# A change to a kernel

A Trainium2 kernel in raw Bass. Each change is traced through the code before it is run; then its result is given, and at the end why.

## The inputs

From the reference program:

~~~python
kernel_name = 'mk_decoder_postln_d1_seqx_r8_3fd1f5'
~~~

The reference program's inputs, by name, type and shape:

~~~text
x: float32 [16, 128, 128]
ctx_1024: float32 [16, 128, 128]
L0_attn_w_qkv: float32 [384, 128]
L0_attn_w_out: float32 [128, 128]
L0_attn_b_out: float32 [128]
L0_xattn_Wq: float32 [128, 8]
L0_xattn_bq: float32 [8]
L0_xattn_Wout: float32 [128, 128]
L0_xattn_bout: float32 [128]
L0_ffn_Wg: float32 [128, 8]
L0_ffn_bg: float32 [8]
L0_ffn_W1: float32 [8, 128, 256]
L0_ffn_b1: float32 [8, 256]
L0_ffn_W2: float32 [8, 256, 128]
L0_ffn_b2: float32 [8, 128]
L0_ffn_gamma: float32 [128]
L0_ffn_beta: float32 [128]
~~~

## The kernel

This version passes the check below. Parts that the changes do not touch are left out, as marked.

~~~python
from contextlib import ExitStack
import concourse.bass as bass
import numpy as np
from concourse import mybir
ALU = mybir.AluOpType
ACT = mybir.ActivationFunctionType
AX_X = mybir.AxisListType.X
F32 = mybir.dt.float32
BF16 = mybir.dt.bfloat16
F32R = mybir.dt.float32r
U32 = mybir.dt.uint32
P = 128
B = 16
S = P
D = P
H, HD = 16, 8
SCALE = HD ** -0.5
QUAD = 4
WIDE = 32
SLOT = 64
# ... lines 21 to 23 left out
STACK = K_AT + H * SLOT
XC = 8
NF = S // 2 + 1
TOPK = int(2 * np.log(256))
E, FF = 8, 256
CH = FF // P
NCH = E * CH
G = 4
# ... lines 32 to 35 left out
QKV = 3 * D + 2 * XC
DEEP = 4
Q_AHEAD = 13
HALF = GT // 2
LOADS = ((0, 1), (1, 4), (4, 8), (8, 12), (12, 16))
# ... lines 41 to 66 left out
def table_columns():
    at, cols = 0, {}
    for name, t in constant_tables().items():
        cols[name] = (at, at + t.shape[1])
# ... lines 71 to 76 left out
def build_program(nc, a, out):
    with ExitStack() as ctx:
        def sb(name, shape, dt=F32):
            return ctx.enter_context(nc.sbuf_tensor(name, shape, dt))
        def sem(name):
            return ctx.enter_context(nc.semaphore(name))
        score_pair = ctx.enter_context(nc.psum_tensor("score_pair", [P, 1024], F32))
        scoreT_pair = ctx.enter_context(nc.psum_tensor("scoreT_pair", [P, 1024], F32))
        bank = [score_pair[:, 0:512], score_pair[:, 512:1024], scoreT_pair[:, 0:512], scoreT_pair[:, 512:1024]]
        bank += [ctx.enter_context(nc.psum_tensor(f"bank{i}", [P, 512], F32)) for i in range(4, 8)]
        qkv_bank, turn_bank, pv_bank, out_bank = bank[4:8]
        later_bank = [bank[i] for i in (0, 1, 0, 1, 2, 3, 0, 1, 2, 3, 0, 1, 2, 3, 0, 1)]
        def hidden_bank(g, c):
# ... lines 90 to 101 stand in the diff
            return table[0:p, cols[name][0]:cols[name][1]]
        ident = tab("ident")
        ident16 = sb("ident16", [P, P], BF16)
        head_ones = sb("head_ones", [P, QUAD * WIDE])
        wqkv = sb("wqkv", [P, 3 * D + XC])
        wo = sb("wo", [P, D + XC])
        xwq = sb("xwq", [P, XC])
# ... lines 109 to 111 left out
        bq_row = sb("bq_row", [1, XC])
        constant_row = sb("constant_row", [1, NF])
        small_b = sb("small_b", [P, 2 * XC])
        xbq = small_b[:, XC:2 * XC]
# ... lines 116 to 128 left out
        xT, cT = (early[:, i * B * S:(i + 1) * B * S].rearrange("p (n s) -> p n s", n=B) for i in range(2))
        prob = [early[:, i * B * S:(i + 1) * B * S].rearrange("p (i j s) -> p i j s", i=QUAD, j=QUAD) for i in range(2, 4)]
        x_ext = sb("x_ext", [P, B, D + 2 * XC])
# ... lines 132 to 142 left out
        qkv_all = sb("qkv_all", [P, B, QKV])
# ... lines 144 to 193 left out
        vk_all = x_ext[:, :, D + XC:D + 2 * XC]
# ... lines 195 to 205 left out
        res = bass.AP(qkv_all, 0, [[B * QKV, P], [GT * D, G], [D, GT], [1, D]])
        names = """attn_w cross_w cross_b small_tables first_ident late_tables proj_w bout_in rows_ready w1_in late_w b2_blocks ident_cast apart cleared ones_ready q_tr q_T v_cleared b2_clear
            mean_ready col_mean flat_w turned turned_kept folded fold_w fold_b
# ... lines 209 to 215 stand in the diff
            hidden hT_ready experts summed added gate_split last_yn last_z last_res b2_high b2_low gate_w_high gate_w_low stored
            y3_stats y3_aggr ve3_ready rs3_ready yn_ready z_ready z_stats z_aggr ve4_ready rs4_ready
            res_ready nmax_ready z_mean z_square last_sd1 last_rs1 first_sd2 first_rs2 second_res third_res last_sd last_rs first_x_out""".split()
# ... lines 219 to 239 left out
        def load(eng, i):
            first, end = LOADS[i]
# ... lines 242 to 366 left out
        def rope_products(eng, n):
            eng.wait_ge(s["qkv_kept"], n + 1)
            wait(eng, s["qk_rot"], n)
            cosines = tab("rope_cos").unsqueeze(1).broadcast_to([P, 2 * H, HD])
            eng.tensor_tensor(rot[:, 0, :].rearrange("p (h d) -> p h d", d=HD), qkv_all[:, n, 0:2 * D].rearrange("p (h d) -> p h d", d=HD),
                              cosines, ALU.mult).then_inc(s["rope_prod"], 1)
            pairs = qkv_all[:, n, 0:2 * D].rearrange("p (h a d) -> p h a d", a=2, d=HD // 2)
            turned = rot[:, 1, :].rearrange("p (h a d) -> p h a d", a=2, d=HD // 2)
            for a in range(2):
                sines = tab("rope_sin")[:, a * (HD // 2):(a + 1) * (HD // 2)].unsqueeze(1).broadcast_to([P, 2 * H, HD // 2])
                eng.tensor_tensor(turned[:, :, a, :], pairs[:, :, 1 - a, :], sines, ALU.mult).then_inc(s["rope_prod"], 1)
        def rope_sum(eng, n):
            eng.wait_ge(s["rope_prod"], 3 * n + 3)
            wait(eng, s["hi"], n)
            wait(eng, s["rest_ready"], n)
            eng.tensor_tensor(qk[:, :], rot[:, 0, :], rot[:, 1, :], ALU.add).then_inc(s["qk_rot"], 1)
        def remainder(eng, n):
            eng.wait_ge(s["hi"], n + 1)
            wait(eng, s["lo"], n)
            wait(eng, s["mid_copy"], n)
            eng.tensor_tensor(heads(rest[:, :]), heads(qk[:, :]), piece(n, 2 * HD, 0), ALU.subtract)\
                .then_inc(s["rest_ready"], 1)
        def third_piece(eng, n):
            eng.wait_ge(s["rest_ready"], n + 1)
            eng.wait_ge(s["mid"], n + 1)
            eng.tensor_tensor(piece(n, HD, 4 * HD), heads(rest[:, :]), piece(n, 0, 3 * HD),
                               ALU.subtract).then_inc(s["lo"], 1)
        def pieces_of_maxima(eng, n):
            eng.wait_ge(s["maxed"], 2 * (n + 1))
            wait(eng, s["m_tr"], n)
            rows = rowmax[:, :].rearrange("p (u a j) -> p u a j", u=2, a=2)
            eng.tensor_copy(maxima_columns(0), rows).then_inc(s["max_rows"], 1)
            eng.wait_ge(s["max_rows"], 2 * n + 1)
            eng.tensor_tensor(maxima_columns(1), rows, maxima_columns(0), ALU.subtract).then_inc(s["max_rows"], 1)
        def normal_rows(eng, n):
            eng.wait_ge(s["rs1_ready"], n + 1)
            eng.tensor_scalar(x1_all[:, n, :], y1[n % DEEP][:, :], mv1[n % DEEP][:, 0:1], rs1[n % DEEP][:, :],
                              ALU.subtract, ALU.mult).then_inc(s["x1_ready"], 1)
        @block.gpsimd
        def _(pool):
# ... lines 407 to 419 left out
            def inverse_deviation(n):
                pool.wait_ge(s["y1_aggr"], n + 1)
                wait(pool, s["rs1_ready"], n)
                pool.tensor_tensor(ve1[:, :], mv1[n % DEEP][:, 1:2], tab("eps")[:, 0:1], ALU.add).then_inc(s["ve1_ready"], 1)
                pool.wait_ge(s["ve1_ready"], n + 1)
                wait(pool, s["x1_ready"], n - DEEP + 1)
                pool.tensor_tensor(rs1[n % DEEP][:, :], ve1[:, :], tab("minus_half")[:, 0:1], ALU.pow)\
                    .then_inc(s["rs1_ready"], 1)
            def pad_v(n):
                if n == 0:
                    pool.wait_ge(s["v_cleared"], 2)
                pool.wait_ge(s["qkv_kept"], n + 1)
                wait(pool, s["pv"], n - 1)
                dst = bass.AP(v_pad[n % 2], 0,
                              [[QUAD * QUAD * WIDE, P], [QUAD * WIDE, QUAD], [WIDE + HD, QUAD], [1, HD]])
                pool.tensor_copy(dst, qkv_all[:, n, 2 * D:3 * D].rearrange("p (j i d) -> p j i d", j=QUAD, i=QUAD))\
                    .then_inc(s["v_padded"], 1)
            def small_columns(n):
                if n == 0:
# ... lines 439 to 445 stand in the diff
                pool.wait_ge(s["w1_high"], i + 1)
                pool.tensor_tensor(w1_part[:, 1, w1_quarter(i)], w1[:, w1_quarter(i)], w1_part[:, 0, w1_quarter(i)].bitcast(F32), ALU.subtract)\
                    .then_inc(s["w1_low"], 1)
            def expand_v(g):
                if g == 0:
# ... lines 451 to 482 stand in the diff
                rope_sum(pool, k - 1)
                third_piece(pool, k - 2)
                small_columns(k - 4)
                inverse_deviation(k - 8)
                remainder(pool, k - 1)
                rope_products(pool, k)
                pad_v(k - 4)
            rope_sum(pool, 15)
            third_piece(pool, 14)
            small_columns(12)
            small_columns(13)
            small_columns(14)
            small_columns(15)
# ... lines 496 to 517 stand in the diff
                if g == 0:
                    pool.wait_ge(s["bout_in"], 16)
                    pool.wait_ge(s["x1_ready"], B)
                else:
                    pool.wait_ge(s["circ_ready"], 1)
                pool.tensor_tensor(x1b[:, g, :, :], x1b[:, g, :, :], bias[:, CROSS_OUT, :].unsqueeze(1).broadcast_to([P, GT, D]),
                                   ALU.add).then_inc(s["x1b_ready"], 1)
            def rsqrt(call, seen, tiles, aggr, mv, ve, ve_ready, rs, rs_ready):
                pool.wait_ge(s[aggr], seen)
                w = tiles.stop - tiles.start
                pool.tensor_tensor(ve[:, tiles], mv[:, tiles, 1], tab("eps")[:, 0:w], ALU.add).then_inc(s[ve_ready], 1)
# ... lines 529 to 573 left out
            def last_row(n):
# ... lines 575 to 579 left out
                pool.tensor_tensor(z[:, n, :], yn[:, n, :], x2b[:, g, n * D:(n + 1) * D], ALU.add).then_inc(s["last_z"], 1)
# ... lines 581 to 598 left out
        def _(act):
            act.dma_start(wqkv[:, 0:3 * D], a["wqkvT"]).then_inc(s["attn_w"], 16)
            act.dma_start(xwq[:, :], a["xwq"]).then_inc(s["cross_w"], 16)
            act.dma_start(table[:, 0:n_small], a["tables"][:, 0:n_small]).then_inc(s["small_tables"], 16)
            act.dma_start(table[:, n_small:n_first], a["tables"][:, n_small:n_first]).then_inc(s["first_ident"], 16)
            act.dma_start(xbq, a["bq"].partition_broadcast(P)).then_inc(s["cross_b"], 16)
            def w1_high_piece(i):
                act.wait_ge(s["w1_in"], 16 * QUAD)
# ... lines 607 to 613 stand in the diff
                    act.wait_ge(s["cleared"], n_stack_clear + 2)
                wait(act, s["k_tr"], n - 1)
                if n - 2 in range(TURNED_Q):
# ... lines 617 to 619 left out
                dst = bass.AP(stack[n % 2], 2 * HD, [[STACK, P], [SLOT, 2 * H], [HD, 3], [1, HD]])
                src = qk[:, :].rearrange("p (h d) -> p h d", d=HD).unsqueeze(2).broadcast_to([P, 2 * H, 3, HD])
                act.activation(dst, src, ACT.Copy).then_inc(s["hi"], 1)
            def second_piece(n):
                act.wait_ge(s["rest_ready"], n + 1)
                act.activation(piece(n, 0, 3 * HD), heads(rest[:, :]), ACT.Copy).then_inc(s["mid"], 1)
            def second_copy(n):
                act.wait_ge(s["rest_ready"], n + 1)
                act.activation(piece(n, 5 * HD, 5 * HD), heads(rest[:, :]), ACT.Copy).then_inc(s["mid_copy"], 1)
            def kT_copy(n):
                act.wait_ge(s["k_tr"], n + 1)
                wait(act, s["scoreT"], 2 * (n - DEEP + 1))
                act.activation(kT[n % DEEP][:, :, :], turned_slots, ACT.Copy).then_inc(s["k_T"], 1)
            def softmax_exp(n, u):
                act.wait_ge(s["scoreT"], 2 * n + u + 1)
                wait(act, s["pv"], n - 1)
                act.activation(prob[n % 2][:, 2 * u:2 * u + 2, :, :],
                               scoreT_pair[:, :].rearrange("p (i j s) -> p i j s", i=2, j=QUAD), ACT.Exp, scale=SCALE)\
                    .then_inc(s["prob_ready"], 1)
            def mT_copy(n):
                act.wait_ge(s["m_tr"], n + 1)
# ... lines 641 to 646 stand in the diff
                act.activation(kf[:, 0, :, :], spectrum, ACT.Copy).then_inc(s["kf_ready"], 1)
                act.activation(kf[:, 1, 0, :], spectrum[:, 1, :], ACT.Copy).then_inc(s["kf_ready"], 1)
                act.activation(kf[:, 1, 1, :], spectrum[:, 0, :], ACT.Copy, scale=-1.0).then_inc(s["kf_ready"], 1)
            eps = tab("eps")[:, 0:1]
# ... lines 651 to 670 stand in the diff
            keep_qkv(5)
            kT_copy(2)
            second_piece(3)
            second_copy(3)
            first_piece(4)
            softmax_exp(0, 0)
            mT_copy(1)
            second_piece(4)
            second_copy(4)
            softmax_exp(0, 1)
            kT_copy(3)
            keep_qkv(6)
# ... lines 683 to 690 stand in the diff
            keep_qkv(7)
            mT_copy(3)
            for k in range(8, 16):
                softmax_exp(k - 6, 0)
                second_piece(k - 2)
                second_copy(k - 2)
                softmax_exp(k - 6, 1)
                kT_copy(k - 3)
                first_piece(k - 1)
# ... lines 700 to 740 stand in the diff
            act.activation(expc[:, :], pv_bank[:, 0:S], ACT.Exp, bias=nmax[:, :]).then_inc(s["expc_ready"], 1)
            act.wait_ge(s["topk"], 3)
# ... lines 743 to 745 left out
            def keep_x_out(g):
                act.wait_ge(s["x_out"], g + 1)
                act.activation(x_kept[:, g, :, :], bank[g].rearrange("p (n d) -> p n d", n=GT), ACT.Copy).then_inc(s["x_kept"], 1)
            def pre(g):
                act.wait_ge(s["x2_tr"], g + 2)
                act.activation(x2T_part[:, 0, :], pv_bank[:, :], ACT.Copy).then_inc(s["x2T_high"], 1)
            def first_pre(half):
                at = slice(HALF * P * half, HALF * P * (half + 1))
                act.wait_ge(s["x2_tr"], half + 1)
                act.activation(x2T_part[:, 0, at], first_x2T_bank[half][:, at], ACT.Copy).then_inc(s["x2T_high"], 1)
# ... lines 756 to 758 left out
            def gateT_copy(g):
                act.wait_ge(s["gate_tr"], g + 1)
                act.activation(gateT[:, :], out_bank[0:3 * GT * E, 0:P], ACT.Copy).then_inc(s["gateT_ready"], 1)
# ... lines 762 to 805 left out
            act.wait_ge(s["y3_aggr"], B)
            act.activation(sd[:, 3:4], mv3[:, GT - 1, 1:2], ACT.Sqrt, bias=eps).then_inc(s["last_sd"], 1)
            statistics_of_z(2)
            act.wait_ge(s["z_aggr"], B - (GT - 1))
            act.activation(sd[:, 4:5], mv4[:, GT - 1, 1:2], ACT.Sqrt, bias=eps).then_inc(s["last_sd"], 1)
            act.wait_ge(s["third_res"], 1)
            act.dma_start(out[B - 2:B - 1].rearrange("n s d -> s n d"), res[:, G - 1, GT - 2:GT - 1, :]).then_inc(s["stored"], 16)
        @block.tensor
        def _(pe):
# ... lines 815 to 817 left out
            def keep_clock(n):
                for _ in range(n):
                    pe.matmul(bank[2][:, 0:P], mean_w[:, :], mean_w[:, :], start=True, stop=True)
            def keep_clock_late(n, free, seen):
                pe.wait_ge(s[seen], B)
                for _ in range(n):
                    pe.matmul(free[:, 2 * P:3 * P], mean_w[:, :], mean_w[:, :], start=True, stop=True)
            def qkv(n):
                for i, (first, end) in enumerate(LOADS):
                    if n == first:
                        pe.wait_ge(s_x[i], 32)
                wait(pe, s["qkv_kept"], n)
                if n == 0:
                    pe.matmul(qkv_bank[:, 0:3 * D], xT[:, n, :], wqkv[:, 0:3 * D], start=True, stop=True)
# ... lines 832 to 841 stand in the diff
                    if n < TURNED_Q:
                        pe.wait_ge(s["q_T"], n + 1)
# ... lines 844 to 846 left out
                for j in range(QUAD):
                    for side in range(2):
                        at = SLOT * side
                        rows = slice(at, at + MROW)
                        mm = pe.matmul(score_pair[:, (QUAD * side + j) * S:(QUAD * side + j + 1) * S], qT[n % DEEP][rows, 2 * j + u, :],
                                       kT[n % DEEP][rows, 2 * j + u, :], start=True, stop=True, tile_position=(at, 0))
                mm.then_inc(s["score"], 1)
            def scoresT(n, u):
# ... lines 855 to 860 left out
                for j in range(QUAD):
                    for side in range(2):
                        at = SLOT * side
                        rows = slice(at, at + SLOT)
                        mm = pe.matmul(scoreT_pair[:, (QUAD * side + j) * S:(QUAD * side + j + 1) * S], kT[n % DEEP][rows, 2 * j + u, :],
                                       qT[n % DEEP][rows, 2 * j + u, :], start=True, stop=True, tile_position=(at, 0))
                mm.then_inc(s["scoreT"], 1)
            def transposes(n, at, dst, done):
                for c in range(H // 2):
                    mm = pe.transpose(dst[:, c, :], stack[n % 2][:, at + 2 * c * SLOT:at + 2 * (c + 1) * SLOT], ident16[:, :])
                mm.then_inc(done, 1)
            def k_transposes(n):
                if n == 0:
                    pe.wait_ge(s["ident_cast"], 1)
                pe.wait_ge(s["lo"], n + 1)
                pe.wait_ge(s["mid_copy"], n + 1)
                wait(pe, s["k_T"], n)
                transposes(n, K_AT, turned_slots, s["k_tr"])
# ... lines 879 to 891 left out
            def weighted(n, u):
# ... lines 893 to 895 left out
                pe.wait_ge(s["prob_ready"], 2 * n + u + 1)
                if u == 0:
                    pe.wait_ge(s["v_padded"], n + 1)
                    wait(pe, s["attn_T"], same_bank_before(n) + 1)
                    if n == ASIDE[0]:
                        pe.wait_ge(s["qkv_kept"], B)
                for i in range(2 * u, 2 * u + 2):
                    for j in range(QUAD):
                        pe.matmul(sum_bank(n)[WIDE * j:WIDE * (j + 1), 0:S], v_pad[n % 2][:, j, i, :], prob[n % 2][:, i, j, :],
                                  start=(i == 0), stop=(i == QUAD - 1), tile_position=(0, WIDE * j),
                                  skip_group_check=True)
                    for j in range(QUAD):
                        mm = pe.matmul(sum_bank(n)[WIDE * j:WIDE * (j + 1), S:2 * S], head_ones[:, i * WIDE:(i + 1) * WIDE], prob[n % 2][:, i, j, :],
                                       start=False, stop=(i == QUAD - 1), tile_position=(0, WIDE * j),
                                       skip_group_check=True)
                if u == 1:
                    mm.then_inc(s["pv"], 1)
            def project(n):
                if n == 0:
                    pe.wait_ge(s["fold_w"], 1)
                pe.wait_ge(s["attn_T"], n + 1)
                wait(pe, s["y1_sum"], n)
                wait(pe, s["m_T"], out_bank_use["maxima"])
                out_bank_use["projections"] += 1
                pe.matmul(out_bank[:, 0:D + XC], attnT[:, :], wo[:, :], start=True, stop=True).then_inc(s["proj"], 1)
# ... lines 921 to 926 left out
            def fold_cross_query():
                pe.wait_ge(s["turned_kept"], 1)
                pe.wait_ge(s["flat_w"], 1)
                pe.matmul(folding[:, 2 * D:2 * D + XC], turned_w[:, 0, :], wqkv[:, 3 * D:3 * D + XC], start=True, stop=True)
# ... lines 931 to 944 stand in the diff
                wait(pe, s["k_T"], B)
                pe.wait_ge(s["rows_ready"], 2)
                pe.matmul(turn_bank[0:NF, 0:P], constant_row[:, :], bq_row[:, :].unsqueeze(1).broadcast_to([1, B, XC]), start=True, stop=False,
                          skip_group_check=True)
                pe.wait_ge(s["x1_ready"], Q_AHEAD)
                pe.matmul(turn_bank[0:NF, 0:Q_AHEAD * XC], dft[:, 0:NF], query_columns(0, Q_AHEAD), start=False, stop=True,
                          skip_group_check=True)
                pe.matmul(turn_bank[0:NF, P:P + Q_AHEAD * XC], dft[:, NF:2 * NF], query_columns(0, Q_AHEAD), start=True, stop=True,
                          skip_group_check=True)
            def finish_query_spectrum():
                pe.wait_ge(s["x1_ready"], B)
                pe.matmul(turn_bank[0:NF, Q_AHEAD * XC:P], dft[:, 0:NF], query_columns(Q_AHEAD, B), start=False, stop=True,
                          skip_group_check=True)
                pe.matmul(turn_bank[0:NF, P + Q_AHEAD * XC:2 * P], dft[:, NF:2 * NF], query_columns(Q_AHEAD, B), start=True, stop=True,
                          skip_group_check=True).then_inc(s["q_freq"], 1)
# ... lines 960 to 962 left out
            qkv(0)
            keep_clock(3)
            qkv(1)
            keep_clock(3)
# ... lines 967 to 982 stand in the diff
            q_transposes(2)
            k_transposes(2)
            scores(1, 1)
            qkv(6)
            keep_clock(2)
            scoresT(0, 0)
            scores(2, 0)
            maxima_transpose(1)
            k_transposes(3)
            scoresT(0, 1)
            scores(2, 1)
            weighted(0, 0)
# ... lines 995 to 1002 stand in the diff
            scores(3, 1)
            weighted(1, 0)
            weighted(1, 1)
            k_transposes(5)
            maxima_transpose(3)
            for k in range(8, 16):
                scoresT(k - 6, 0)
                scores(k - 4, 0)
                qkv(k)
                project(k - 7)
                scoresT(k - 6, 1)
                scores(k - 4, 1)
                weighted(k - 6, 0)
                weighted(k - 6, 1)
                k_transposes(k - 2)
# ... lines 1018 to 1027 stand in the diff
            maxima_transpose(12)
            k_transposes(14)
# ... lines 1030 to 1052 stand in the diff
            weighted(13, 1)
            scoresT(14, 1)
# ... lines 1055 to 1070 stand in the diff
            idft = tab("idft", NF)
            for k in range(2):
                mm = pe.matmul(pv_bank[:, 0:S], lag[:, k, :], idft[:, k * S:(k + 1) * S], start=(k == 0), stop=(k == 1))
            mm.then_inc(s["corr_ready"], 1)
            keep_clock(11)
# ... lines 1076 to 1079 left out
            def cross_out(g):
                pe.wait_ge(s["vx_ready"], g + 1)
                for n in range(GT):
                    mm = pe.matmul(bank[g][:, n * D:(n + 1) * D],
                                   vx[:, g, n, :, :].rearrange("p r c -> p (r c)"), mix[:, :], start=True, stop=True)
                mm.then_inc(s["x_out"], 1)
            def x2_transpose(g):
                pe.wait_ge(s["x2_ready"], GT * (g + 1))
                pe.wait_ge(s["x2T_low"], g + 1)
                for n in range(GT):
                    mm = pe.transpose(pv_bank[:, n * P:(n + 1) * P], x2[:, n, :], ident)
                mm.then_inc(s["x2_tr"], 1)
            def first_transpose(half):
                for n in range(HALF * half, HALF * (half + 1)):
                    pe.wait_ge(s["x2_ready"], n + 1)
                    mm = pe.transpose(first_x2T_bank[half][:, n * P:(n + 1) * P], x2[:, n, :], ident)
                mm.then_inc(s["x2_tr"], 1)
            def logits(g):
# ... lines 1098 to 1101 left out
                for n in range(GT):
                    dst = out_bank[:, 2 * n * E:2 * (n + 1) * E]
                    pe.matmul(dst, x2T_part[:, 0, n * P:(n + 1) * P], gate_w_part[:, :, :].rearrange("p k e -> p (k e)"),
                              start=True, stop=False, skip_group_check=True)
                    mm = pe.matmul(dst[:, 0:E], x2T_part[:, 1, n * P:(n + 1) * P], gate_w_part[:, 0, :],
# ... lines 1107 to 1115 left out
            def hidden(g, first, end):
                if first == 0:
                    pe.wait_ge(s["x2T_high"], g + 2)
                for c in range(first, end):
# ... lines 1120 to 1129 left out
                    for k, (w, x) in enumerate(((0, 0), (1, 0), (0, 1))):
                        if c == 0 and x == 1:
                            pe.wait_ge(s["x2T_low"], g + 2)
                        mm = pe.matmul(hidden_bank(g, c)[:, :], w1_part[:, w, c * P:(c + 1) * P], x2T_part[:, x, :],
# ... lines 1134 to 1147 left out
            def experts(g, n):
                for half in range(2):
                    k = 2 * n + half
                    wait(pe, s["summed"], 4 * (2 * GT * g + k - 3))
                    for e4 in range(E // 2):
                        e = half * (E // 2) + e4
                        for c in range(CH):
# ... lines 1155 to 1157 left out
                            mm = pe.matmul(expert_bank[k % 4][:, e4 * D:(e4 + 1) * D],
# ... lines 1159 to 1178 left out
            for half in range(2):
                for n in range(HALF * half, HALF * (half + 1)):
                    mm = pe.matmul(first_cross_bank[half][:, n * D:(n + 1) * D],
# ... lines 1182 to 1204 left out
        def _(dve):
            def maxima(n, u):
                dve.wait_ge(s["score"], 2 * n + u + 1)
                if u == 0:
                    wait(dve, s["max_rows"], 2 * n)
                dve.tensor_reduce(rowmax[:, H // 2 * u:H // 2 * (u + 1)],
                                  score_pair[:, :].rearrange("p (r t) -> p r t", t=S), AX_X, ALU.max).then_inc(s["maxed"], 1)
            def qT_copy(n):
                dve.wait_ge(s["q_tr"], n + 1)
                dve.tensor_copy(qT[n % DEEP][:, :, :], q_turned_slots).then_inc(s["q_T"], 1)
            def reciprocal(n):
                dve.wait_ge(s["pv"], n + 1)
                if n >= ASIDE[0]:
                    dve.wait_ge(s["attn_T"], n)
                dve.reciprocal(rden[:, :], sum_bank(n)[:, S:2 * S]).then_inc(s["rden_ready"], 1)
            def divide(n):
                dve.wait_ge(s["rden_ready"], n + 1)
                wait(dve, s["proj"], n)
                dve.tensor_tensor(attnT[:, :], sum_bank(n)[:, 0:S], rden[:, :], ALU.mult).then_inc(s["attn_T"], 1)
            def residual_sum(n):
                dve.wait_ge(s["proj"], n + 1)
                dve.wait_ge(s["xb_ready"], n // GT + 1)
                dve.wait_ge(s["xe_ready"], n + 1)
                wait(dve, s["x1_ready"], n - DEEP + 1)
                dve.tensor_tensor(y1[n % DEEP][:, :], out_bank[:, 0:D + XC], x_ext[:, n, 0:D + XC], ALU.add).then_inc(s["y1_sum"], 1)
            def residual(g):
                dve.wait_ge(s_xn[g], 16)
                if g == 0:
                    dve.wait_ge(s["proj_w"], 16 * n_proj_w)
                rows = x_ext[:, g * GT:(g + 1) * GT, 0:D]
                dve.tensor_tensor(rows, rows, bias[:, B_OUT, :].unsqueeze(1).broadcast_to([P, GT, D]), ALU.add)\
                    .then_inc(s["xb_ready"], 1)
            def statistics_of_rows(n):
                dve.wait_ge(s["y1_sum"], n + 1)
                wait(dve, s["y1_aggr"], n - 1)
                dve.bn_stats(st1[n % 2][:, :], y1[n % DEEP][:, 0:D]).then_inc(s["y1_stats"], 1)
            def mean_and_variance(n):
                dve.wait_ge(s["y1_stats"], n + 1)
                apart(dve)
                dve.bn_aggr(mv1[n % DEEP][:, :], st1[n % 2][:, :]).then_inc(s["y1_aggr"], 1)
            def keep_turned():
                dve.wait_ge(s["turned"], 1)
                dve.tensor_copy(turned_w[:, :, :], bank[3][:, 0:2 * D].rearrange("p (a e) -> p a e", a=2)).then_inc(s["turned_kept"], 1)
            def keep_folded():
                dve.wait_ge(s["folded"], 1)
                dve.tensor_copy(wo[:, D:D + XC], bank[3][:, 2 * D:2 * D + XC]).then_inc(s["fold_w"], 1)
                dve.tensor_copy(small_b[:, 0:XC], bank[3][:, 2 * D + XC:2 * D + 2 * XC]).then_inc(s["fold_b"], 1)
            dve.memset(mean_w[:, :], 1.0 / D).then_inc(s["mean_ready"], 1)
            dve.memset(mstack[:, :], 0.0).then_inc(s["apart"], 1)
            dve.memset(constant_row[:, 1:NF], 0.0).then_inc(s["rows_ready"], 1)
            dve.memset(constant_row[:, 0:1], float(S)).then_inc(s["rows_ready"], 1)
            dve.wait_ge(s["col_mean"], 1)
            dve.scalar_tensor_tensor(wqkv[:, 3 * D:3 * D + XC], xwq[:, :], 1.0 / D, bank[2][:, 0:XC], ALU.add, ALU.subtract)\
                .then_inc(s["flat_w"], 1)
            dve.wait_ge(s["first_ident"], 16)
            dve.tensor_copy(ident16[:, :], ident).then_inc(s["ident_cast"], 1)
# ... lines 1261 to 1279 stand in the diff
            qT_copy(2)
# ... lines 1281 to 1300 stand in the diff
                    normal_rows(dve, k - 9)
                residual_sum(k - 7)
                maxima(k - 4, 1)
                statistics_of_rows(k - 7)
                pieces_of_maxima(dve, k - 4)
                reciprocal(k - 6)
# ... lines 1307 to 1353 stand in the diff
            divide(15)
            statistics_of_rows(14)
            mean_and_variance(14)
            residual_sum(15)
            statistics_of_rows(15)
            mean_and_variance(15)
# ... lines 1360 to 1362 left out
            dve.reciprocal(rs1[(B - 1) % DEEP][:, :], sd[:, 0:1]).then_inc(s["last_rs1"], 1)
            dve.wait_ge(s["last_rs1"], 1)
            for columns in (slice(D, D + XC), slice(0, D)):
                dve.tensor_scalar(x1_all[:, B - 1, columns], y1[(B - 1) % DEEP][:, columns], mv1[(B - 1) % DEEP][:, 0:1],
                                  rs1[(B - 1) % DEEP][:, :], ALU.subtract, ALU.mult).then_inc(s["x1_ready"], 1)
            dve.wait_ge(s["late_w"], 16 * n_late)
            dve.wait_ge(s["q_freq"], 1)
            dve.wait_ge(s["kf_ready"], 3)
            for k in range(2):
                dve.tensor_tensor_reduce(prod[:, k, :], turn_bank[0:NF, 0:2 * P], kf[:, k, :, :].rearrange("p a n -> p (a n)"),
                                         1.0, 0.0, ALU.mult, ALU.add, reim[:, k:k + 1]).then_inc(s["spec_sum"], 1)
            dve.wait_ge(s["spec_sum"], 2)
            cosm, sinm = (tab("idft_mean", NF)[:, k * S:(k + 1) * S] for k in range(2))
            dve.tensor_scalar(part[:, 0, :], cosm, reim[:, 0:1], None, ALU.mult).then_inc(s["spec_part"], 1)
            dve.tensor_scalar(part[:, 1, :], cosm, reim[:, 1:2], None, ALU.mult).then_inc(s["spec_part"], 1)
            dve.wait_ge(s["spec_part"], 1)
# ... lines 1379 to 1645 left out
~~~

## The check

Each version is built for the chip and then run in the instruction-level simulator with its race detector on. The run must end, and the outputs must be finite and agree with the reference within bounds. A version can fail by a data race, a semaphore race, a deadlock, NaN or inf, wrong values, a read of memory that it has not written, or a refusal by the build. The simulator fills memory that was never written with NaN and refuses most reads of bytes that still belong to an earlier tile.

## Change 1, to the kernel above

~~~diff
--- before.py
+++ after.py
@@ -90,12 +90,16 @@
             return later_bank[c] if g else bank[c % 4]
         first_x2T_bank = (pv_bank, qkv_bank)
         first_cross_bank = (turn_bank, bank[0])
-        ASIDE = (11, 13, 15)
+        ASIDE = (13, 15)
+        KEYS_BEHIND = 4
+        def qkv_columns(n):
+            return QKV if n < KEYS_BEHIND else 3 * D + XC
         def sum_bank(n):
             return qkv_bank if n in ASIDE else pv_bank
         def same_bank_before(n):
             return max([i for i in range(n) if (i in ASIDE) == (n in ASIDE)], default=-1)
         expert_bank = bank[4:6] + bank[2:4]
+        late_keys = scoreT_pair[:, 0:(B - KEYS_BEHIND) * XC]
         cols, n_cols = table_columns()
         table = sb("table", [P, n_cols])
         def tab(name, p=P):
@@ -209,7 +213,7 @@
             qkv qkv_kept rope_prod qk_rot hi rest_ready mid mid_copy lo k_tr k_T score maxed max_rows m_tr m_T
             scoreT prob_ready pv v_padded rden_ready attn_T proj xb_ready xe_ready y1_sum y1_stats y1_aggr ve1_ready rs1_ready
             x1_ready x1b_ready
-            k_freq kf_ready q_freq spec_sum spec_part lag_ready corr_ready topk
+            keys_behind keys_kept k_freq kf_ready q_freq spec_sum spec_part lag_ready corr_ready topk
             expc_ready expk_ready krec_ready circ_ready mix_ready mix_kept
             vx_ready x_out x_kept y2_sum first_sums y2_stats y2_aggr ve2_ready rs2_ready x2_ready x2b_ready x2_tr x2T_high x2T_low w1_high w1_low
             logit_ready route gap_ready egap_ready gate_ready gate_tr gateT_ready b2_mixed acc_ready
@@ -439,7 +443,8 @@
                     pool.wait_ge(s["fold_b"], 1)
                     pool.wait_ge(s["cross_b"], 16)
                 pool.wait_ge(s["qkv_kept"], n + 1)
-                pool.tensor_tensor(x_ext[:, n, D:D + 2 * XC], qkv_all[:, n, 3 * D:QKV], small_b[:, :], ALU.add)\
+                cols = qkv_columns(n) - 3 * D
+                pool.tensor_tensor(x_ext[:, n, D:D + cols], qkv_all[:, n, 3 * D:3 * D + cols], small_b[:, 0:cols], ALU.add)\
                     .then_inc(s["xe_ready"], 1)
             pool.wait_ge(s["small_tables"], 16)
             def w1_low_piece(i):
@@ -451,32 +456,32 @@
                     pool.wait_ge(s["xe_ready"], B)
                 src = vk_all.rearrange("p (g n) c -> p g n c", g=G)[:, g, :, :].unsqueeze(2).broadcast_to([P, GT, H, XC])
                 pool.tensor_copy(vx[:, g, :, :, :], src).then_inc(s["vx_ready"], 1)
+            pad_v(0)
             rope_products(pool, 2)
             rope_sum(pool, 2)
             rope_products(pool, 3)
             remainder(pool, 2)
-            pad_v(0)
             rope_sum(pool, 3)
+            pad_v(1)
             third_piece(pool, 2)
+            remainder(pool, 3)
             rope_products(pool, 4)
-            remainder(pool, 3)
             rope_sum(pool, 4)
             third_piece(pool, 3)
             remainder(pool, 4)
             rope_products(pool, 5)
             third_piece(pool, 4)
             rope_sum(pool, 5)
+            pad_v(2)
             small_columns(0)
             small_columns(1)
-            pad_v(1)
-            small_columns(2)
-            pad_v(2)
             remainder(pool, 5)
             rope_products(pool, 6)
             rope_sum(pool, 6)
             third_piece(pool, 5)
             pad_v(3)
             remainder(pool, 6)
+            small_columns(2)
             rope_products(pool, 7)
             small_columns(3)
             for k in range(8, 16):
@@ -496,22 +501,22 @@
             remainder(pool, 15)
             expand_v(0)
             expand_v(1)
+            expand_v(2)
             third_piece(pool, 15)
-            expand_v(2)
             expand_v(3)
             pad_v(12)
             w1_low_piece(0)
-            pad_v(13)
-            inverse_deviation(8)
             w1_low_piece(1)
             w1_low_piece(2)
+            pad_v(13)
             w1_low_piece(3)
             pad_v(14)
+            inverse_deviation(8)
             inverse_deviation(9)
-            pad_v(15)
             inverse_deviation(10)
             inverse_deviation(11)
             inverse_deviation(12)
+            pad_v(15)
             inverse_deviation(13)
             inverse_deviation(14)
             def add_cross_bias(g):
@@ -607,7 +612,8 @@
                 act.activation(w1_part[:, 0, w1_quarter(i)], w1[:, w1_quarter(i)], ACT.Copy).then_inc(s["w1_high"], 1)
             def keep_qkv(n):
                 act.wait_ge(s["qkv"], n + 1)
-                act.activation(qkv_all[:, n, :], qkv_bank[:, 0:QKV], ACT.Copy).then_inc(s["qkv_kept"], 1)
+                cols = qkv_columns(n)
+                act.activation(qkv_all[:, n, 0:cols], qkv_bank[:, 0:cols], ACT.Copy).then_inc(s["qkv_kept"], 1)
             def first_piece(n):
                 act.wait_ge(s["qk_rot"], n + 1)
                 if n == 0:
@@ -641,6 +647,9 @@
                 if n >= 2:
                     act.wait_ge(s_m[(n - 2) % DEEP], 32 * landed(n - 2))
                 act.activation(mT[n % 2][:, :], maxima_slot, ACT.Copy).then_inc(s["m_T"], 1)
+            def keep_late_keys():
+                act.wait_ge(s["keys_behind"], 1)
+                act.activation(vk_all[:, KEYS_BEHIND:B, :], late_keys.rearrange("p (n c) -> p n c", c=XC), ACT.Copy).then_inc(s["keys_kept"], 1)
             def key_spectrum():
                 act.wait_ge(s["k_freq"], 1)
                 spectrum = pv_bank[0:NF, 0:2 * P].rearrange("p (a n) -> p a n", a=2)
@@ -651,20 +660,20 @@
             def function_table(i, function):
                 act.activation(warm[:, i:i + 1], eps, function)
             keep_qkv(0)
+            keep_qkv(1)
             first_piece(0)
-            keep_qkv(1)
+            keep_qkv(2)
             second_piece(0)
             second_copy(0)
-            keep_qkv(2)
             first_piece(1)
-            kT_copy(0)
             keep_qkv(3)
             second_piece(1)
+            kT_copy(0)
+            second_copy(1)
             first_piece(2)
-            second_copy(1)
             keep_qkv(4)
+            kT_copy(1)
             second_piece(2)
-            kT_copy(1)
             second_copy(2)
             first_piece(3)
             mT_copy(0)
@@ -683,8 +692,8 @@
             first_piece(5)
             mT_copy(2)
             softmax_exp(1, 0)
+            second_copy(5)
             second_piece(5)
-            second_copy(5)
             softmax_exp(1, 1)
             kT_copy(4)
             first_piece(6)
@@ -700,41 +709,42 @@
                 keep_qkv(k)
                 mT_copy(k - 4)
             softmax_exp(10, 0)
-            kT_copy(13)
             second_piece(14)
             second_copy(14)
+            kT_copy(13)
             softmax_exp(10, 1)
             first_piece(15)
             softmax_exp(11, 0)
+            second_copy(15)
+            mT_copy(12)
             second_piece(15)
-            mT_copy(12)
-            second_copy(15)
             kT_copy(14)
             softmax_exp(11, 1)
-            kT_copy(15)
             w1_high_piece(0)
+            w1_high_piece(1)
+            w1_high_piece(2)
+            w1_high_piece(3)
             mT_copy(13)
             softmax_exp(12, 0)
+            kT_copy(15)
             softmax_exp(12, 1)
-            w1_high_piece(1)
             mT_copy(14)
             softmax_exp(13, 0)
-            w1_high_piece(2)
             softmax_exp(13, 1)
-            w1_high_piece(3)
             mT_copy(15)
             softmax_exp(14, 0)
             softmax_exp(14, 1)
             softmax_exp(15, 0)
             softmax_exp(15, 1)
             function_table(0, ACT.Sqrt)
-            key_spectrum()
             act.wait_ge(s["late_w"], 16 * n_late)
+            keep_late_keys()
             act.activation(gate_w_part[:, 0, :], gate_w[:, :], ACT.Copy).then_inc(s["gate_w_high"], 1)
             act.wait_ge(s["b2_blocks"], 16 * 3 * GT)
             act.activation(b2_part[:, :, :], b2d[:, :, :], ACT.Copy).then_inc(s["b2_high"], 1)
             act.wait_ge(s["y1_aggr"], B)
             act.activation(sd[:, 0:1], mv1[(B - 1) % DEEP][:, 1:2], ACT.Sqrt, bias=eps).then_inc(s["last_sd1"], 1)
+            key_spectrum()
             function_table(1, ACT.Exp)
             act.wait_ge(s["topk"], 2)
             act.wait_ge(s["nmax_ready"], 1)
@@ -832,10 +842,12 @@
                     pe.wait_ge(s["cross_w"], 16)
                     pe.matmul(bank[2][:, 0:XC], mean_w[:, :], xwq[:, :], start=True, stop=True).then_inc(s["col_mean"], 1)
                     pe.wait_ge(s["flat_w"], 1)
-                    pe.matmul(qkv_bank[:, 3 * D:3 * D + XC], xT[:, n, :], wqkv[:, 3 * D:3 * D + XC], start=True, stop=True)
+                    mm = pe.matmul(qkv_bank[:, 3 * D:3 * D + XC], xT[:, n, :], wqkv[:, 3 * D:3 * D + XC], start=True, stop=True)
                 else:
-                    pe.matmul(qkv_bank[:, 0:3 * D + XC], xT[:, n, :], wqkv[:, :], start=True, stop=True)
-                pe.matmul(qkv_bank[:, 3 * D + XC:QKV], cT[:, n, :], xwq[:, :], start=True, stop=True).then_inc(s["qkv"], 1)
+                    mm = pe.matmul(qkv_bank[:, 0:3 * D + XC], xT[:, n, :], wqkv[:, :], start=True, stop=True)
+                if n < KEYS_BEHIND:
+                    mm = pe.matmul(qkv_bank[:, 3 * D + XC:QKV], cT[:, n, :], xwq[:, :], start=True, stop=True)
+                mm.then_inc(s["qkv"], 1)
             def scores(n, u):
                 if u == 0:
                     pe.wait_ge(s["k_T"], n + 1)
@@ -931,14 +943,22 @@
                 pe.matmul(folding[:, 2 * D + XC:2 * D + 2 * XC], turned_w[:, 1, :], wqkv[:, 3 * D:3 * D + XC], start=True, stop=True)\
                     .then_inc(s["folded"], 1)
             dft = tab("dft")
-            def spectrum(dst, src, done):
-                pe.matmul(dst[0:NF, 0:P], dft[:, 0:NF], src, start=True, stop=True)
-                pe.matmul(dst[0:NF, P:2 * P], dft[:, NF:2 * NF], src, start=True, stop=True).then_inc(s[done], 1)
+            def keys(first, end):
+                for n in range(first, end):
+                    at = (n - KEYS_BEHIND) * XC
+                    mm = pe.matmul(late_keys[:, at:at + XC], cT[:, n, :], xwq[:, :], start=True, stop=True, skip_group_check=True)
+                if end == B:
+                    mm.then_inc(s["keys_behind"], 1)
             def key_spectrum():
                 pe.wait_ge(s["xe_ready"], B)
                 pe.wait_ge(s["late_tables"], 32)
+                pe.wait_ge(s["rows_ready"], 2)
                 pe.wait_ge(s["attn_T"], B - 1)
-                spectrum(pv_bank, vk_all, "k_freq")
+                pe.wait_ge(s["keys_kept"], 1)
+                behind = bq_row[:, :].unsqueeze(1).broadcast_to([1, B - KEYS_BEHIND, XC])
+                pe.matmul(pv_bank[0:NF, 0:P], dft[:, 0:NF], vk_all, start=True, stop=False, skip_group_check=True)
+                pe.matmul(pv_bank[0:NF, KEYS_BEHIND * XC:P], constant_row[:, :], behind, start=False, stop=True, skip_group_check=True)
+                pe.matmul(pv_bank[0:NF, P:2 * P], dft[:, NF:2 * NF], vk_all, start=True, stop=True, skip_group_check=True).then_inc(s["k_freq"], 1)
             def query_columns(first, end):
                 return x1_all[:, first:end, D:D + XC]
             def start_query_spectrum():
@@ -967,16 +987,17 @@
             turn_projection()
             keep_clock(2)
             qkv(2)
+            keep_clock(2)
+            qkv(3)
             q_transposes(0)
             k_transposes(0)
-            qkv(3)
+            qkv(4)
             scores(0, 0)
-            qkv(4)
-            scores(0, 1)
             k_transposes(1)
             q_transposes(1)
+            fold_cross_query()
+            scores(0, 1)
             qkv(5)
-            fold_cross_query()
             keep_clock(2)
             scores(1, 0)
             maxima_transpose(0)
@@ -995,8 +1016,8 @@
             weighted(0, 1)
             k_transposes(4)
             maxima_transpose(2)
+            scoresT(1, 0)
             scores(3, 0)
-            scoresT(1, 0)
             qkv(7)
             project(0)
             scoresT(1, 1)
@@ -1018,10 +1039,11 @@
                 maxima_transpose(k - 4)
             scoresT(10, 0)
             scores(12, 0)
-            project(9)
+            keep_clock_late(2, qkv_bank, "qkv_kept")
             scoresT(10, 1)
             scores(12, 1)
             weighted(10, 0)
+            project(9)
             scores(13, 0)
             scoresT(11, 0)
             weighted(10, 1)
@@ -1030,23 +1052,23 @@
             scores(13, 1)
             scoresT(11, 1)
             weighted(11, 0)
-            k_transposes(15)
             scores(14, 0)
             weighted(11, 1)
             maxima_transpose(13)
             scoresT(12, 0)
             scores(14, 1)
+            k_transposes(15)
             project(10)
             scoresT(12, 1)
-            weighted(12, 0)
             keep_clock_late(1, turn_bank, "k_T")
             scores(15, 0)
+            weighted(12, 0)
             maxima_transpose(14)
             scoresT(13, 0)
+            scores(15, 1)
+            weighted(12, 1)
+            scoresT(13, 1)
             project(11)
-            scores(15, 1)
-            scoresT(13, 1)
-            weighted(12, 1)
             weighted(13, 0)
             maxima_transpose(15)
             scoresT(14, 0)
@@ -1055,16 +1077,18 @@
             project(12)
             weighted(14, 0)
             scoresT(15, 0)
+            project(13)
             weighted(14, 1)
             scoresT(15, 1)
-            project(13)
             weighted(15, 0)
             weighted(15, 1)
             project(14)
+            keys(KEYS_BEHIND, 13)
+            project(15)
+            keys(13, B)
+            start_query_spectrum()
             key_spectrum()
-            start_query_spectrum()
-            project(15)
-            keep_clock(7)
+            keep_clock(2)
             finish_query_spectrum()
             keep_clock(7)
             pe.wait_ge(s["lag_ready"], 2)
@@ -1261,19 +1285,18 @@
             dve.wait_ge(s["small_tables"], 16)
             rope_products(dve, 0)
             rope_sum(dve, 0)
+            rope_products(dve, 1)
             remainder(dve, 0)
-            rope_products(dve, 1)
+            rope_sum(dve, 1)
             third_piece(dve, 0)
-            rope_sum(dve, 1)
             residual(0)
+            remainder(dve, 1)
             qT_copy(0)
-            remainder(dve, 1)
-            residual(1)
+            keep_turned()
+            third_piece(dve, 1)
             maxima(0, 0)
-            third_piece(dve, 1)
-            keep_turned()
+            qT_copy(1)
             maxima(0, 1)
-            qT_copy(1)
             pieces_of_maxima(dve, 0)
             keep_folded()
             maxima(1, 0)
@@ -1281,20 +1304,21 @@
             maxima(1, 1)
             pieces_of_maxima(dve, 1)
             maxima(2, 0)
+            residual(1)
+            maxima(2, 1)
             residual(2)
-            maxima(2, 1)
             pieces_of_maxima(dve, 2)
             reciprocal(0)
             divide(0)
             maxima(3, 0)
             residual(3)
+            residual_sum(0)
             maxima(3, 1)
-            residual_sum(0)
+            statistics_of_rows(0)
             pieces_of_maxima(dve, 3)
-            statistics_of_rows(0)
             reciprocal(1)
+            mean_and_variance(0)
             divide(1)
-            mean_and_variance(0)
             for k in range(8, 16):
                 maxima(k - 4, 0)
                 if live(k - 9):
@@ -1307,47 +1331,47 @@
                 mean_and_variance(k - 7)
                 divide(k - 6)
             maxima(12, 0)
-            residual_sum(9)
             maxima(12, 1)
             pieces_of_maxima(dve, 12)
+            residual_sum(9)
             maxima(13, 0)
             reciprocal(10)
+            divide(10)
             maxima(13, 1)
             statistics_of_rows(9)
-            divide(10)
             pieces_of_maxima(dve, 13)
             maxima(14, 0)
             reciprocal(11)
             maxima(14, 1)
+            divide(11)
+            pieces_of_maxima(dve, 14)
             residual_sum(10)
-            pieces_of_maxima(dve, 14)
-            divide(11)
             maxima(15, 0)
+            mean_and_variance(9)
             normal_rows(dve, 7)
+            statistics_of_rows(10)
+            maxima(15, 1)
+            mean_and_variance(10)
+            pieces_of_maxima(dve, 15)
             residual_sum(11)
-            maxima(15, 1)
-            pieces_of_maxima(dve, 15)
-            mean_and_variance(9)
             reciprocal(12)
-            statistics_of_rows(10)
-            mean_and_variance(10)
+            statistics_of_rows(11)
             divide(12)
-            statistics_of_rows(11)
+            normal_rows(dve, 8)
+            normal_rows(dve, 9)
+            reciprocal(13)
             mean_and_variance(11)
-            reciprocal(13)
-            normal_rows(dve, 8)
+            divide(13)
             residual_sum(12)
-            normal_rows(dve, 9)
+            statistics_of_rows(12)
             normal_rows(dve, 10)
-            statistics_of_rows(12)
-            divide(13)
+            normal_rows(dve, 11)
             mean_and_variance(12)
-            normal_rows(dve, 11)
-            reciprocal(14)
             residual_sum(13)
-            divide(14)
             statistics_of_rows(13)
             mean_and_variance(13)
+            reciprocal(14)
+            divide(14)
             normal_rows(dve, 12)
             reciprocal(15)
             residual_sum(14)
~~~

### Trace

1. Hunks in diff order.
   - `ASIDE` drops 11. `KEYS_BEHIND = 4`, `qkv_columns` and `late_keys = scoreT_pair[:, 0:96]` (in bank 2) are new.
   - Semaphores `keys_behind` and `keys_kept` are new.
   - `small_columns` writes 16 columns of `x_ext` for n < 4 and 8 for n >= 4.
   - Pool order changes: `pad_v`, `small_columns(2)`, `remainder`, `expand_v(2)`, `w1_low_piece`, `inverse_deviation`.
   - `keep_qkv` copies 400 or 392 columns.
   - `keep_late_keys` is new on ACT and writes `vk_all[:, 4:16, :]`. ACT order changes.
   - PE `qkv` omits the cT product for n >= 4. `keys` is new, and `key_spectrum` gains a bias product and waits.
   - PE and DVE orders change, with `project(15)`, `keys` and `start_query_spectrum` ahead of `key_spectrum`.

2. `ASIDE`: does tile 11 overwrite sums in pv_bank? `same_bank_before(11)` is 10, so `weighted(11, 0)` waits for `attn_T` >= 11, which is `divide(10)`. That needs `proj` >= 10, and `project(9)` stands earlier on PE. On DVE `divide(10)` follows `reciprocal(10)`, which needs `pv` 11 from `weighted(10, 1)`, also earlier on PE. Tile 12 waits for `attn_T` >= 12. `divide(11)` needs `project(10)`, which PE issues before `weighted(12, 0)`. No cycle there.

3. `keep_clock_late(2, qkv_bank, "qkv_kept")` writes columns 256 to 383 after all 16 copies out of qkv_bank. The first later aside sum is `weighted(13, 0)` on the same PE queue. The Trainium skill's PSUM page states that matmuls complete in program order, so this write precedes that group.

4. `late_keys` in bank 2: who last reads the bank? `softmax_exp(15, 1)` on ACT does. `weighted(15, 1)` waits for `prob_ready` >= 2*15 + 1 + 1 = 32, and PE issues `keys(4, 13)` after it. The read is over. The offsets are (4-4)*8 = 0 for n = 4, 64 for n = 12 and 88 for n = 15, so 96 columns in all.
   `keep_clock` also writes `bank[2][:, 0:P]`. Its first call after `keys` follows `key_spectrum`, which waits for `keys_kept` >= 1. The copy out is therefore finished.

5. `key_spectrum` accumulation: the first product covers columns 0 to 127 with start=True. The bias product adds onto columns 32 to 127. The third overwrites 128 to 255, after the sums it must not disturb are issued. All go to pv_bank after `attn_T` >= 15, and tile 15 uses qkv_bank. The bias row covers exactly the 12 late tiles, whose key columns carry no bias.

6. Waits round the end: ACT `keep_late_keys` needs `keys_behind`, which comes after `project(15)`. That needs `divide(15)` and `residual_sum(14)`, neither of which waits for ACT work placed after `keep_late_keys`. `start_query_spectrum` needs `x1_ready` >= 13. `normal_rows(12)` needs `inverse_deviation(12)`, placed before `pad_v(15)`, and `pad_v(15)` needs only `pv` 14. `inverse_deviation(12)` needs `y1_aggr` 13, from `project(12)`, ahead of `weighted(14, 0)`. No hang shows.

7. `vk_all` bytes. `vk_all = x_ext[:, :, D + XC:D + 2 * XC]`, columns 136 to 143. Who writes them per tile now?
   - n = 0 to 3: `qkv_columns(n)` is 400, `cols` is 16, and Pool writes columns 128 to 143.
   - n = 4, 8, 15: `qkv_columns(n)` is 3*128 + 8 = 392, `cols` is 8, and Pool writes 128 to 135 only.
   For tiles 4 to 15 the shown writer is `keep_late_keys`. `residual` touches only columns 0:D.

8. Who reads them? `key_spectrum` waits for `keys_kept`. The other reader is `expand_v(g)` on Pool: `src = vk_all...[:, g, :, :]`, copied to `vx[:, g]`. Its guard is `pool.wait_ge(s["xe_ready"], B)` when g is 0, and nothing else. Is `xe_ready` = 16 enough? Each `small_columns` call increments it once even with `cols` = 8, so after `small_columns(15)` the wait passes with no late key stored. `expand_v(0)` reads tiles 0 to 3, which are written. `expand_v(1)` reads tiles 4 to 7, `expand_v(2)` tiles 8 to 11 and `expand_v(3)` tiles 12 to 15, none of them written.

9. Could the keys still arrive first? Pool runs `expand_v(1)`, `(2)`, `(3)`, then `pad_v(12)` to `pad_v(15)`. PE `weighted(15, 0)` waits for `v_padded` >= 16. Only after `weighted(15, 1)` does PE issue `keys`, and only after that does ACT store the columns. The queue order and the chain `v_padded` -> `pv` work -> `keys_behind` thus put the write after the read on every schedule. The Trainium skill's GPSIMD page describes each core taking its next instruction after finishing its share, with completion joined over all eight, so `v_padded` = 16 also says the earlier copies are done. The read and the write are therefore ordered, in the wrong direction. It is not an unordered pair.

10. What do the three copies fetch? `x_ext` is its own `sb` allocation, and no shown line other than the removed part of `small_columns` fills columns 136 to 143 for tiles 4 to 15. The simulator fills such bytes with NaN, and `vx[:, 1:4]` receives them. `cross_out(g)` waits for `vx_ready` >= g + 1 and multiplies `vx[:, g, n]` by `mix` into `bank[g]`, and `keep_x_out` copies that on towards the output. If some left-out line did fill the bytes, the values would still not be the late keys.

11. cT lives in `early` and is now read until the end of attention. Whether a later tensor shares those bytes stands in left-out lines, so nothing is claimed on it. The swapped `second_copy` and `second_piece` calls each wait for `rest_ready` alone and write different pieces. `third_piece` waits for `mid`, which still comes from the same queue. The four `w1_high_piece` calls wait only for their DMA. Those reorderings raise nothing further.

12. Weighing: steps 8 to 10 are certain on every schedule, because the Pool copies must precede the store of the late keys. The pair is ordered, so a race report is less likely than the content fault. Never-written bytes enter `vx` as NaN and reach the cross-attention output. The forecast is a NaN on the way. A direct report of the unwritten read is the nearest alternative, and wrong finite values come after that.

Verdict before the run: it produces NaN or inf (chance of passing: 4 in 100).

### Result

The version read memory that it had not written, or went out of bounds.

~~~text
RuntimeError: Attempt to read data for sbuf tensor x_ext (id: 29) accessed memory that's uninitialized
~~~

## Trying a fix

Step 8 found it: the message's x_ext (id 29) is what expand_v(1) reads at tiles 4 to 7. The copies need keys_kept and a place behind pad_v(15). They also need xbq, which late keys lack; likewise start_query_spectrum lost its late_tables guard.

~~~diff
--- before.py
+++ after.py
@@ -455,6 +455,11 @@
                 if g == 0:
                     pool.wait_ge(s["xe_ready"], B)
+                    pool.wait_ge(s["keys_kept"], 1)
                 src = vk_all.rearrange("p (g n) c -> p g n c", g=G)[:, g, :, :].unsqueeze(2).broadcast_to([P, GT, H, XC])
-                pool.tensor_copy(vx[:, g, :, :, :], src).then_inc(s["vx_ready"], 1)
+                if g * GT < KEYS_BEHIND:
+                    pool.tensor_copy(vx[:, g, :, :, :], src).then_inc(s["vx_ready"], 1)
+                else:
+                    shift = xbq.unsqueeze(1).unsqueeze(1).broadcast_to([P, GT, H, XC])
+                    pool.tensor_tensor(vx[:, g, :, :, :], src, shift, ALU.add).then_inc(s["vx_ready"], 1)
             pad_v(0)
             rope_products(pool, 2)
@@ -500,9 +505,5 @@
             small_columns(15)
             remainder(pool, 15)
-            expand_v(0)
-            expand_v(1)
-            expand_v(2)
             third_piece(pool, 15)
-            expand_v(3)
             pad_v(12)
             w1_low_piece(0)
@@ -520,4 +521,8 @@
             inverse_deviation(13)
             inverse_deviation(14)
+            expand_v(0)
+            expand_v(1)
+            expand_v(2)
+            expand_v(3)
             def add_cross_bias(g):
                 if g == 0:
@@ -964,4 +969,5 @@
             def start_query_spectrum():
                 wait(pe, s["k_T"], B)
+                pe.wait_ge(s["late_tables"], 32)
                 pe.wait_ge(s["rows_ready"], 2)
                 pe.matmul(turn_bank[0:NF, 0:P], constant_row[:, :], bq_row[:, :].unsqueeze(1).broadcast_to([1, B, XC]), start=True, stop=False,
~~~

All four copies now follow the store, and their wait stands behind every Pool call that attention or the x1 rows need, so no cycle shows. Groups 1 to 3 add xbq, since key_spectrum adds the bias only to its own sums. The late_tables wait covers dft, which likely arrives with those tables. Risks are the double broadcast on Pool and a left-out tensor sharing the bytes of cT; passing is still the likelier end. Chance of passing: 70 in 100.

The patched version passed the check.

The pass confirms that the copies now follow the store; no chip ran the patched version. It cures the fault. "The copies need keys_kept" is too wide for `expand_v(0)`, which reads only tiles 0 to 3: it could have kept its place under `xe_ready`, with the `keys_kept` wait moved to `g == 1`. With that wait left at `g == 0`, the old place would deadlock, because `pad_v(12)` to `pad_v(15)` stand behind it. No run tested the `xbq` addition or the `late_tables` wait alone. The diff does move `start_query_spectrum` ahead of the `late_tables` wait in `key_spectrum`, but that it needs the wait rests on left-out lines: whether `dft` lies in those tables is not printed.

## Why change 1 failed

A wait on a semaphore covers only the bytes whose writes are ordered before the increments that it counts. Before the change `small_columns` stored all 16 columns of a tile, so `xe_ready` at 16 vouched for the key columns too. With 8 columns stored for the late tiles, the same count no longer does; `keys_kept` does.

By the code a chip is harmed too: `vx` would hold stale bytes for 12 of 16 tiles (not run on a chip).

The trace in hindsight. The place of the fault was found, but the form of failure forecast was not: NaN was expected, and the simulator refused the read. Steps 8 and 9 decided it: `xe_ready` guards the copies, and the order of the queues puts the store after them.

Step 10 is false in "`vx[:, 1:4]` receives them": the read itself raised the error. Step 12 repeats this in "Never-written bytes enter `vx` as NaN and reach the cross-attention output". Step 10 also says that "no shown line other than the removed part of `small_columns`" fills the late key columns; `keep_late_keys` does, though only after the copies, as steps 7 and 9 say. Step 6 says `pad_v(15)` "needs only `pv` 14"; it also waits for `qkv_kept` 16.

Step 5 saw that the late keys "carry no bias" but did not follow that into `vx`. The patched version adds `xbq` in `expand_v` for groups 1 to 3. The left-out lines are the same before and after the change, so they do not make up for the bias that `small_columns` no longer adds.

Step 11 left open whether a later tensor shares the bytes of `early`; the lines that would tell are left out.

To carry over. When a change hands part of a buffer to a later writer under a new semaphore, check every reader of that part: one still guarded by the old semaphore, which counts as before, can read the part unwritten.
